# A change to a kernel

A Trainium2 kernel in raw Bass. Each change is traced through the code before it is run; then its result is given, and at the end why.

## The kernel

This version passes the check below. Parts that the changes do not touch are left out, as marked.

~~~python
from contextlib import ExitStack
import numpy as np
import concourse.bass as bass
from concourse import mybir
F32 = mybir.dt.float32
I32 = mybir.dt.int32
U32 = mybir.dt.uint32
ALU = mybir.AluOpType
ACT = mybir.ActivationFunctionType
AX_X = mybir.AxisListType.X
P = 128
EPS = 1e-5
FLT_MAX = float(np.finfo(np.float32).max)
NAN_TO_NUM_INF = 1e4
def gnn_moe_program(nc, x, src, dst, ew, conv, gate_w, gate_b, w1, b1, w2, b2, out):
    N, D = x.shape
    (E,) = src.shape
    NE, _, F = w1.shape
    H = D // P
    TILES = -(-N // P)
    TAIL = N - (TILES - 1) * P
    NPAD = TILES * P
# ... lines 23 to 37 stand in the diff
    ST = ESLOT // P
    ROW = 2 * D + 2
    FAR = 1 << 20
    assert CAP <= ESLOT
    XG = [(0, 6), (6, 12), (12, 18), (18, TILES)]
    h_dram = [nc.dram_tensor(f"h{l}", (N, D), F32, kind="Internal").ap() for l in range(2)]
    ebuf = nc.dram_tensor("expert_rows", (NE * ESLOT, ROW), F32, kind="Internal").ap()
    with ExitStack() as ctx:
        def sb(name, shape, dt=F32):
            return ctx.enter_context(nc.sbuf_tensor(name, shape, dt))
        def sem(name):
# ... lines 49 to 55 stand in the diff
        edges = aggT[:, :, :].rearrange("p h n -> p (h n)")
        GE = GROUPS * P
# ... lines 58 to 82 stand in the diff
        we1 = sb("we1", [P, 2, H, F])
        we2 = sb("we2", [P, 2, FT, D])
        be2 = sb("be2", [1, 2, D])
        st = sb("st", [P, TILES, 6])
        mv = sb("mv", [P, TILES, 2])
        sd = sb("sd", [P, TILES])
        sq = sb("sq", [P, TILES])
        rs = sb("rs", [P, TILES])
        bst = sb("bst", [P, H, NB, 6])
# ... lines 92 to 100 left out
        rank_i = sb("rank_i", [P, NE], I32)
        rank = sb("rank", [P, NE])
        base_i = sb("base_i", [P, NE], I32)
        base = sb("base", [P, NE])
# ... lines 105 to 108 left out
        tok_i = sb("tok_i", [P, TILES], I32)
        tok_f = sb("tok_f", [P, TILES])
# ... lines 111 to 113 left out
        inT = [b[:, FT * ESLOT:(FT + H) * ESLOT].rearrange("p (h s) -> p h s", h=H) for b in (xf, zf)]
        erow = [af[:, i * ST * ROW:(i + 1) * ST * ROW].rearrange("p (s r) -> p s r", s=ST) for i in range(2)]
        yv = af[:, 2 * ST * ROW:2 * ST * ROW + D]
# ... lines 117 to 123 stand in the diff
        meta_in = sem("meta_in")
        small_in = sem("small_in")
        consts = sem("consts")
        pads = sem("pads")
        tail_zero = sem("tail_zero")
        fill_ready = sem("fill_ready")
        filled = sem("filled")
        dve_chain = sem("dve_chain")
        meta_f = sem("meta_f")
        meta_rel = sem("meta_rel")
        pe_meta = sem("pe_meta")
        metaE_done = sem("metaE_done")
        var_ready = sem("var_ready")
        sqrt_done = sem("sqrt_done")
        rows_norm = sem("rows_norm")
        pe_tr = sem("pe_tr")
        tr_out = sem("tr_out")
        pe_h = sem("pe_h")
        h_out = sem("h_out")
        h_stored = sem("h_stored")
        staged = sem("staged")
        pool_go = sem("pool_go")
# ... lines 146 to 151 stand in the diff
        bvar_ready = sem("bvar_ready")
        bsqrt_done = sem("bsqrt_done")
        coef_ready = sem("coef_ready")
        y_out = sem("y_out")
        act_in = sem("act_in")
# ... lines 157 to 170 left out
        in_out = sem("in_out")
# ... lines 172 to 179 left out
        B2, G, B, BNG, BNB = range(5)
        VEC = NE * FT
        def vec(l, which, h=None):
            c = VEC + (l * 5 + which) * H
            return cols[:, c:c + H] if h is None else cols[:, c + h:c + h + 1]
# ... lines 185 to 191 stand in the diff
            xt = x[0:(TILES - 1) * P, :].rearrange("(t p) d -> p t d", p=P)
            for g, (a, b) in enumerate(XG):
                if b == TILES:
                    sp.wait_ge(tail_zero, 1)
                    sp.dma_start(rows[0:TAIL, TILES - 1, D:2 * D], x[(TILES - 1) * P:, :]).then_inc(x_in[g], 16)
                    b -= 1
                sp.dma_start(rows[:, a:b, D:2 * D], xt[:, a:b, :]).then_inc(x_in[g], 16)
            whole, rest = CHUNKS - 1 - (GROUPS - 1) * P, E - (CHUNKS - 1) * P
            sp.wait_ge(meta_zero, 4)
            for ap, to in ((src, metaI[:, 0]), (dst, metaI[:, 1]), (ew, metaF[:, 2])):
                g3, cut = (GROUPS - 1) * P * P, (CHUNKS - 1) * P
# ... lines 203 to 221 stand in the diff
                sp.dma_start(be2[:, e % 2, :], b2[e:e + 1, :]).then_inc(w_in[e % 2], 16)
            for l in range(2):
                ht = h_dram[l][0:(TILES - 1) * P, :].rearrange("(t p) d -> p t d", p=P)
                for a, b in XG:
                    sp.wait_ge(h_out, l * NP + -(-b // 2))
                    if b == TILES:
                        b -= 1
# ... lines 229 to 234 stand in the diff
            for a, b in XG:
                sp.wait_ge(x1_ready, -(-b // 2))
                if b == TILES:
                    b -= 1
                    sp.dma_start(out[b * P:, :], rows[0:TAIL, b, D:2 * D]).then_inc(x1_stored, 16)
                sp.dma_start(ot[:, a:b, :], rows[:, a:b, D:2 * D]).then_inc(x1_stored, 16)
            sp.wait_ge(dispatched, 16 * TILES)
            for e in range(NE):
                if e >= 2:
                    sp.wait_ge(y_ready, ST * (e - 1))
# ... lines 245 to 252 left out
        def _(pool):
# ... lines 254 to 260 left out
            nc.gpsimd.iota(base_i[:, :], [[ESLOT, NE]], base=0, channel_multiplier=0).then_inc(consts, 1)
            nc.gpsimd.iota(tok_i[:, :], [[P, TILES]], base=0, channel_multiplier=1).then_inc(consts, 1)
            nc.gpsimd.memset(ident[:, :], 0.0).then_inc(consts, 1)
            nc.gpsimd.memset(upper[:, :], 1.0).then_inc(consts, 1)
            nc.gpsimd.memset(ones[:, :], 1.0).then_inc(consts, 1)
            pool.wait_ge(consts, 8)
            nc.gpsimd.affine_select(out=ident[:, :], in_=ident[:, :], compare_op=ALU.not_equal, fill=1.0, base=0,
                                    pattern=[[-1, P]], channel_multiplier=1).then_inc(consts, 1)
            nc.gpsimd.affine_select(out=upper[:, :], in_=upper[:, :], compare_op=ALU.is_ge, fill=0.0, base=0,
                                    pattern=[[1, P]], channel_multiplier=-1).then_inc(consts, 1)
# ... lines 271 to 279 stand in the diff
                    for b in range(2):
                        pool.wait_ge(staged, i * 2 + (l * (BLOCKS + 1) + b + 1))
                        pool.sem_inc(pool_go, 1)
                        for k in range(BLOCK):
                            nc.gpsimd.indirect_dma_start(
# ... lines 285 to 290 stand in the diff
                    out=ebuf, out_offset=bass.IndirectOffsetOnAxis(ap=slot_i[:, t:t + 1], axis=0),
                    in_=rows[:, t, :], in_offset=None, bounds_check=NE * ESLOT - 1, oob_is_err=False,
                ).then_inc(dispatched, 16)
            pool.wait_ge(x1_stored, 16 * 5)
            for i in range(NE * ST):
                e, s = divmod(i, ST)
                pool.wait_ge(y_ready, i + 1)
                nc.gpsimd.indirect_dma_start(
                    out=out, out_offset=bass.IndirectOffsetOnAxis(ap=erow[e % 2][:, s, 2 * D:2 * D + 1].bitcast(I32), axis=0),
                    in_=yo[:, i % 4, :], in_offset=None, bounds_check=N - 1, oob_is_err=False,
                ).then_inc(y_sent[i % 4], 16)
# ... lines 302 to 317 stand in the diff
                    a = relT[:, g, :] if k == 1 else metaF[:, k, g, :]
# ... lines 319 to 372 stand in the diff
                pe.wait_ge(act_in, (NB + need) * H)
                if j >= 2:
                    pe.wait_ge(x1_ready, j - 1)
                for k in range(w):
                    for h in range(H):
# ... lines 378 to 385 stand in the diff
                    for h in range(H):
                        nc.tensor.matmul(o, aggT[:, h, (t + k) * P:(t + k + 1) * P], gw[:, h, :], start=(h == 0), stop=False)
                    mm = nc.tensor.matmul(o, ones[0:1, :], gb[:, :], start=False, stop=True)
            mm.then_inc(pe_gate, 1)
            pe.wait_ge(hot_ready, 1)
# ... lines 391 to 404 stand in the diff
                    n = e * FT + f
                    if n >= 3:
                        pe.wait_ge(hid_out, n - 2)
                    for h in range(H):
# ... lines 409 to 414 stand in the diff
                    if n >= 3:
                        pe.wait_ge(y_read, n - 2)
                    o = bank[5 + n % 3][:, 0:D]
                    for f in range(FT):
                        nc.tensor.matmul(o, hid[e % 2][:, f, s * P:(s + 1) * P], we2[:, e % 2, f, :], start=(f == 0), stop=False)
# ... lines 420 to 464 stand in the diff
                    act.wait_ge(coef_ready, 2 * l + k + 1)
                    for n in range(NB * H):
                        j, fo = divmod(n, H)
                        a = zT[:, fo, 512 * j:512 * j + WIDTH[j]]
                        if k == 0:
                            nc.scalar.activation(a, a, ACT.Relu, bias=bof[:, fo:fo + 1], scale=bsc[:, fo:fo + 1]).then_inc(y_out, 1)
                        elif l == 0:
                            nc.scalar.activation(a, a, ACT.Relu, bias=bof[:, fo:fo + 1], scale=bsc[:, fo:fo + 1]).then_inc(act_in, 1)
# ... lines 473 to 480 stand in the diff
                act.wait_ge(pe_in, e + 1)
                if e >= 2:
                    act.wait_ge(pe_y, ST * (e - 1))
                for h in range(H):
                    c = nc.scalar.copy(inT[e % 2][:, h, :], bank[h][:, :])
                c.then_inc(in_out, 1)
                for f in range(FT):
                    n = e * FT + f
                    act.wait_ge(pe_hid, n + 1)
                    nc.scalar.activation(hid[e % 2][:, f, 0:CAP], bank[2 + n % 3][:, 0:CAP], ACT.Relu,
                                         bias=expert_bias(e, f)).then_inc(hid_out, 1)
        @block.vector
        def _(dve):
            chain = [0]
            def then(ins):
# ... lines 496 to 585 stand in the diff
                    then(c)
                    nc.vector.tensor_scalar(bsd[:, :], bmv[:, :, 1], EPS, None, ALU.add).then_inc(bvar_ready, 1)
# ... lines 588 to 591 left out
                    nc.vector.tensor_tensor(bof[:, :], vec(l, (B, BNB)[k]), bms[:, :], ALU.subtract).then_inc(coef_ready, 1)
            dve.wait_ge(coef_ready, 4)
            for n in range(NB * H):
                j, fo = divmod(n, H)
# ... lines 596 to 608 left out
            def each(a):
                return a[:, :].rearrange("p (o e) -> p o e", o=1).broadcast_to([P, TILES, NE])
# ... lines 611 to 659 left out
    conv = []
# ... lines 661 to 681 left out
~~~

## The check

Each version is built for the chip and then run in the instruction-level simulator with its race detector on. The run must end, and the outputs must be finite and agree with the reference within bounds. A version can fail by a data race, a semaphore race, a deadlock, NaN or inf, wrong values, a read of memory that it has not written, or a refusal by the build. The simulator fills memory that was never written with NaN and refuses most reads of bytes that still belong to an earlier tile.

## Change 1, to the kernel above

~~~diff
--- before.py
+++ after.py
@@ -23,15 +23,18 @@
     CHUNKS = -(-E // P)
     GROUPS = -(-CHUNKS // P)
     CROSS = TILES - 1
-    SLOTS = CHUNKS + CROSS
-    BLOCK = 10
-    GROUP = 5
+    BLOCK = 8
+    GROUP = 4
     BODY = 2 * BLOCK
-    ITER = SLOTS // BODY
-    BLOCKS = SLOTS // BLOCK
-    NGROUP = SLOTS // GROUP
-    assert SLOTS % BODY == 0 and H == 2
+    ITER = CHUNKS // BODY
+    BLOCKS = CHUNKS // BLOCK
+    NGROUP = CHUNKS // GROUP
+    XGROUP = CROSS // GROUP
+    assert CROSS <= 24 and 96 + CHUNKS <= 512
+    assert CHUNKS % BODY == 0 and CROSS % GROUP == 0 and H == 2
     NB = -(-N // 512)
+    EARLY = [-(-(CHUNKS * 512 * (j + 1) // N + 10) // BODY) for j in range(NB)]
+    EARLY = [i for i in EARLY if i <= ITER - 3]
     FT = F // P
     CAP = max(1, -(-5 * N // (4 * NE)))
     ESLOT = 512
@@ -49,7 +52,7 @@
             return ctx.enter_context(nc.semaphore(name))
         rows = sb("rows", [P, TILES, ROW])
         xnT = sb("xnT", [P, H, NPAD])
-        aggT = sb("aggT", [P, H, NPAD])
+        aggT = sb("aggT", [P, H, NPAD + P])
         zT = sb("zT", [P, H, NPAD])
         msgs = sb("msgs", [P, BODY, D])
         S = sb("S", [P, 2 * GROUP, P])
@@ -58,25 +61,31 @@
         metaI = edges[:, 0:2 * GE].bitcast(I32).rearrange("p (k g e) -> p k g e", k=2, e=P)
         metaF = edges[:, 2 * GE:5 * GE].rearrange("p (k g e) -> p k g e", k=3, e=P)
         relT = edges[:, 5 * GE:6 * GE].rearrange("p (g e) -> p g e", e=P)
-        metaE = sb("metaE", [P, 3, SLOTS + BLOCK])
+        metaE = sb("metaE", [P, 3, CHUNKS + BLOCK])
+        metaX = sb("metaX", [P, 3, CROSS])
+        idx_x = sb("idx_x", [P, CROSS], I32)
         idx_now = sb("idx_now", [P, 2, BLOCK], I32)
         relw_now = sb("relw_now", [P, 2, 2, BLOCK])
-        offs = sb("offs", [1, SLOTS], I32)
+        offs_f = sb("offs_f", [1, CHUNKS])
+        offs = sb("offs", [1, CHUNKS], I32)
+        late_f = sb("late_f", [1, NB + 1])
+        late_i = sb("late_i", [1, 1], I32)
         iota_i = sb("iota_i", [P, P], I32)
         iota_f = sb("iota_f", [P, P])
         bound_i = sb("bound_i", [P, CROSS], I32)
         bound = sb("bound", [P, CROSS])
-        le_first, gt_first, pick = (
+        gt_first, pick = (
             edges[:, 6 * GE + P + k * GROUPS * CROSS:6 * GE + P + (k + 1) * GROUPS * CROSS].rearrange("p (g u) -> p g u", g=GROUPS)
-            for k in range(3))
-        t0 = sb("t0", [P, GROUPS])
-        t0n = sb("t0n", [P, GROUPS])
+            for k in range(2))
+        nfar = sb("nfar", [P, GROUPS])
         ident = sb("ident", [P, P])
         upper = sb("upper", [P, P])
         ones = sb("ones", [P, P])
         wc = sb("wc", [P, 2, 2, H, D])
         b1row = sb("b1row", [1, 2, D])
         colsrc = edges[:, 6 * GE:6 * GE + P]
+        farW = edges[:, 7 * GE:8 * GE].rearrange("p (g e) -> p g e", e=P)
+        far = edges[:, 8 * GE:9 * GE].rearrange("p (g e) -> p g e", e=P)
         cols = sb("cols", [P, P])
         gw = sb("gw", [P, H, NE])
         gb = sb("gb", [1, NE])
@@ -117,7 +126,7 @@
         ymask = af[:, 2 * ST * ROW + D:2 * ST * ROW + 2 * D]
         ya = af[:, 2 * ST * ROW + 2 * D:2 * ST * ROW + 3 * D]
         yo = msgs[:, 0:4, :]
-        fill = msgs[:, 0:3, :].rearrange("p c d -> p (c d)")[:, 0:ROW]
+        fill = zT[:, 0, 0:ROW]
         bank = [ctx.enter_context(nc.psum_tensor(f"bank{i}", [P, 512], F32)) for i in range(8)]
         x_in = [sem(f"x_in{g}") for g in range(len(XG))]
         meta_zero = sem("meta_zero")
@@ -146,6 +155,14 @@
         got = [sem(f"got{j}") for j in range(BODY)]
         s_ready = sem("s_ready")
         p_ready = sem("p_ready")
+        late_ready = sem("late_ready")
+        pe_far = sem("pe_far")
+        x_got = sem("x_got")
+        x_s = sem("x_s")
+        x_p = sem("x_p")
+        x_acc = sem("x_acc")
+        x_z = sem("x_z")
+        x_zout = sem("x_zout")
         acc_done = sem("acc_done")
         pe_z = sem("pe_z")
         z_out = sem("z_out")
@@ -185,7 +202,7 @@
         PAIRS = [(2 * j, min(2, TILES - 2 * j)) for j in range(-(-TILES // 2))]
         NP = len(PAIRS)
         WIDTH = [min(512, N - 512 * j) for j in range(NB)]
-        ACC = GROUP + SLOTS
+        ACC = GROUP + CHUNKS
         block = ctx.enter_context(nc.Block())
         @block.sync
         def _(sp):
@@ -203,19 +220,6 @@
                 sp.dma_start(to[:, 0:GROUPS - 1, :], ap[0:g3].rearrange("(g c e) -> c g e", c=P, e=P)).then_inc(meta_in, 16)
                 sp.dma_start(to[0:whole, GROUPS - 1, :], ap[g3:cut].rearrange("(c e) -> c e", e=P)).then_inc(meta_in, 16)
                 sp.dma_start(to[whole:whole + 1, GROUPS - 1, 0:rest], ap[cut:E].rearrange("(c e) -> c e", c=1)).then_inc(meta_in, 16)
-            for l in range(2):
-                for k in range(2):
-                    sp.dma_start(wc[:, l, k], conv[l]["w1" if k == 0 else "w2"].rearrange("(h p) n -> p h n", p=P)).then_inc(small_in, 16)
-                sp.dma_start(b1row[:, l, :], conv[l]["b1"].rearrange("(a n) -> a n", a=1)).then_inc(small_in, 16)
-                for k, name in enumerate(("b2", "g", "b", "bng", "bnb")):
-                    r = VEC + (l * 5 + k) * H
-                    sp.dma_start(colsrc[r:r + H, :], conv[l][name].rearrange("(h p) -> h p", p=P)).then_inc(small_in, 16)
-            sp.dma_start(colsrc[0:NE * FT, :], b1.rearrange("e (f p) -> (e f) p", p=P)).then_inc(small_in, 16)
-            sp.dma_start(gw[:, :, :], gate_w.rearrange("(h p) n -> p h n", p=P)).then_inc(small_in, 16)
-            sp.dma_start(gb[:, :], gate_b.rearrange("(a n) -> a n", a=1)).then_inc(small_in, 16)
-            sp.wait_ge(fill_ready, 2)
-            for i in range(NE * ST):
-                sp.dma_start(ebuf[i * P:(i + 1) * P, :], fill).then_inc(filled, 16)
             def load_expert(e):
                 sp.dma_start(we1[:, e % 2], w1[e].rearrange("(h p) f -> p h f", p=P)).then_inc(w_in[e % 2], 16)
                 sp.dma_start(we2[:, e % 2], w2[e].rearrange("(f p) n -> p f n", p=P)).then_inc(w_in[e % 2], 16)
@@ -229,6 +233,9 @@
                         sp.dma_start(h_dram[l][b * P:, :], rows[0:TAIL, b, 0:D]).then_inc(h_stored, 16)
                     sp.dma_start(ht[:, a:b, :], rows[:, a:b, 0:D]).then_inc(h_stored, 16)
                 if l == 0:
+                    sp.wait_ge(fill_ready, 2)
+                    for i in range(NE * ST):
+                        sp.dma_start(ebuf[i * P:(i + 1) * P, :], fill).then_inc(filled, 16)
                     load_expert(0)
                     load_expert(1)
             ot = out[0:(TILES - 1) * P, :].rearrange("(t p) d -> p t d", p=P)
@@ -271,9 +278,9 @@
             nc.gpsimd.memset(fill, 0.0).then_inc(fill_ready, 1)
             pool.wait_ge(fill_ready, 1)
             nc.gpsimd.memset(fill[:, 2 * D:2 * D + 1].bitcast(I32), FAR).then_inc(fill_ready, 1)
-            nc.gpsimd.memset(metaE[:, :, SLOTS:], 0.0).then_inc(pads, 1)
+            nc.gpsimd.memset(metaE[:, :, CHUNKS:], 0.0).then_inc(pads, 1)
             nc.gpsimd.memset(zT[:, :, N:], 0.0).then_inc(pads, 1)
-            pool.wait_ge(filled, 16 * NE * ST)
+            late = None
             for l in range(2):
                 pool.wait_ge(h_stored, 16 * 5 * (l + 1))
                 with pool.Fori(0, ITER, 1) as i:
@@ -285,6 +292,21 @@
                                 out=msgs[:, b * BLOCK + k, :], out_offset=None, in_=h_dram[l],
                                 in_offset=bass.IndirectOffsetOnAxis(ap=idx_now[:, b, k:k + 1], axis=0),
                             ).then_inc(got[b * BLOCK + k], 16)
+                if late is None:
+                    pool.wait_ge(late_ready, 1)
+                    late = pool.value_load(late_i[0:1, 0:1], min_val=0, max_val=E + NB)
+                with pool.If(late > 0):
+                    pool.wait_ge(acc_done, (l + 1) * ACC)
+                    for u in range(CROSS):
+                        if u >= BODY and u % GROUP == 0:
+                            pool.wait_ge(x_acc, l * CROSS + u - BODY + GROUP)
+                        nc.gpsimd.indirect_dma_start(
+                            out=msgs[:, u % BODY, :], out_offset=None, in_=h_dram[l],
+                            in_offset=bass.IndirectOffsetOnAxis(ap=idx_x[:, u:u + 1], axis=0),
+                        ).then_inc(x_got, 16)
+                        if u % GROUP == GROUP - 1:
+                            pool.wait_ge(x_got, 16 * (l * CROSS + u + 1))
+            pool.wait_ge(filled, 16 * NE * ST)
             pool.wait_ge(slots_ready, 1)
             for t in range(TILES):
                 nc.gpsimd.indirect_dma_start(
@@ -302,16 +324,35 @@
         @block.tensor
         def _(pe):
             pe.wait_ge(consts, 10)
-            def rows_to_T(n, col0):
-                for j, (t, w) in enumerate(PAIRS):
-                    pe.wait_ge(rows_norm, n * TILES + t + w)
-                    if j >= 2:
-                        pe.wait_ge(tr_out, n * NP + j - 1)
+            def rows_to_T(n, j):
+                t, w = PAIRS[j]
+                pe.wait_ge(rows_norm, n * TILES + t + w)
+                if j >= 2:
+                    pe.wait_ge(tr_out, n * NP + j - 1)
+                for h in range(H):
+                    for k in range(w):
+                        mm = nc.tensor.transpose(bank[6 + j % 2][:, h * 256 + k * P:h * 256 + (k + 1) * P],
+                                                 rows[:, t + k, h * P:(h + 1) * P], ident[:, :])
+                mm.then_inc(pe_tr, 1)
+            def h_rows(l, j):
+                t, w = PAIRS[j]
+                if l == 0:
+                    pe.wait_ge(tr_out, j + 1)
+                else:
+                    pe.wait_ge(act_in, min(NB, -(-(t + w) * P // 512)) * H)
+                if j >= 2:
+                    pe.wait_ge(h_out, l * NP + j - 1)
+                for k in range(w):
+                    o = bank[4 + j % 2][:, k * D:(k + 1) * D]
                     for h in range(H):
-                        for k in range(w):
-                            mm = nc.tensor.transpose(bank[col0 + j % 2][:, h * 256 + k * P:h * 256 + (k + 1) * P],
-                                                     rows[:, t + k, h * P:(h + 1) * P], ident[:, :])
-                    mm.then_inc(pe_tr, 1)
+                        nc.tensor.matmul(o, (xnT, zT)[l][:, h, (t + k) * P:(t + k + 1) * P], wc[:, l, 0, h, :], start=(h == 0), stop=False)
+                    mm = nc.tensor.matmul(o, ones[0:1, :], b1row[:, l, :], start=False, stop=True)
+                mm.then_inc(pe_h, 1)
+            def z_block(j, fo, b):
+                for h in range(H):
+                    mm = nc.tensor.matmul(bank[b][:, 0:WIDTH[j]], wc[:, l, 1, h, fo * P:(fo + 1) * P],
+                                          aggT[:, h, 512 * j:512 * j + WIDTH[j]], start=(h == 0), stop=(h == H - 1))
+                return mm
             pe.wait_ge(meta_rel, 1)
             for k in range(3):
                 for g in range(GROUPS):
@@ -319,54 +360,74 @@
                     mm = nc.tensor.transpose(bank[k][:, g * P:(g + 1) * P], a, ident[:, :])
             for k in range(3):
                 for g in range(GROUPS):
-                    mm = nc.tensor.matmul(bank[3][:, k * 32:k * 32 + CROSS], metaF[:, k, g, :], pick[:, g, :],
+                    a = farW[:, g, :] if k == 2 else metaF[:, k, g, :]
+                    mm = nc.tensor.matmul(bank[3][:, k * 32:k * 32 + CROSS], a, pick[:, g, :],
                                           start=(g == 0), stop=(g == GROUPS - 1))
             for g in range(GROUPS):
-                mm = nc.tensor.matmul(bank[4][0:1, g * P:(g + 1) * P], t0n[:, g:g + 1], ident[:, :], start=True, stop=True)
+                nc.tensor.matmul(bank[3][0:1, 24:25], nfar[:, g:g + 1], ones[:, 0:1], start=(g == 0), stop=(g == GROUPS - 1))
+            for g in range(GROUPS):
+                nc.tensor.matmul(bank[3][0:1, 96 + g * P:min(96 + (g + 1) * P, 512)], metaF[:, 1, g, 0:1], ident[:, 0:min(P, CHUNKS - g * P)], start=True, stop=True)
             pe.wait_ge(small_in, 16 * 19)
-            mm = nc.tensor.transpose(bank[5][:, 0:P], colsrc, ident[:, :])
-            mm.then_inc(pe_meta, 1)
-            rows_to_T(0, 6)
+            nc.tensor.transpose(bank[5][:, 0:P], colsrc, ident[:, :]).then_inc(pe_meta, 1)
+            for j in range(NP + 2):
+                if j < NP:
+                    rows_to_T(0, j)
+                if j == 2:
+                    pe.wait_ge(metaE_done, 4)
+                if j >= 2:
+                    h_rows(0, j - 2)
+            late = None
             for l in range(2):
-                srcT = xnT if l == 0 else zT
-                for j, (t, w) in enumerate(PAIRS):
-                    if l == 0:
-                        pe.wait_ge(tr_out, j + 1)
-                    else:
-                        pe.wait_ge(act_in, min(NB, (t + w) * P // 512 + 1 if ((t + w) * P) % 512 else (t + w) * P // 512) * H)
-                    if j >= 2:
-                        pe.wait_ge(h_out, l * NP + j - 1)
-                    if j == 0:
-                        pe.wait_ge(metaE_done, 5)
-                    for k in range(w):
-                        o = bank[j % 2][:, k * D:(k + 1) * D]
-                        for h in range(H):
-                            nc.tensor.matmul(o, srcT[:, h, (t + k) * P:(t + k + 1) * P], wc[:, l, 0, h, :], start=(h == 0), stop=False)
-                        mm = nc.tensor.matmul(o, ones[0:1, :], b1row[:, l, :], start=False, stop=True)
-                    mm.then_inc(pe_h, 1)
-                pe.wait_ge(h_out, (l + 1) * NP)
-                with pe.Fori(0, ITER, 1) as i:
-                    for q in range(4):
-                        pe.wait_ge(s_ready, i * 4 + (l * (NGROUP + 1) + q + 1))
-                        pe.wait_ge(acc_done, i * (4 * GROUP) + (l * ACC + q * GROUP))
+                if l:
+                    for j in range(NP):
+                        h_rows(1, j)
+                for n, (a, b) in enumerate(zip([0] + EARLY, EARLY + [ITER])):
+                    with pe.Fori(a, b, 1) as i:
+                        for q in range(4):
+                            pe.wait_ge(s_ready, i * 4 + (l * (NGROUP + 1) + q + 1))
+                            pe.wait_ge(acc_done, i * (4 * GROUP) + (l * ACC + q * GROUP))
+                            for k in range(GROUP):
+                                j = q * GROUP + k
+                                pe.wait_ge(got[j], i * 16 + 16 * (l * ITER + 1))
+                                o = bank[2 * (q % 2) + k // 2]
+                                for h in range(H):
+                                    mm = nc.tensor.matmul(o[:, (k % 2) * 256 + h * P:(k % 2) * 256 + (h + 1) * P],
+                                                          msgs[:, j, h * P:(h + 1) * P], S[:, (q % 2) * GROUP + k, :],
+                                                          start=True, stop=True)
+                            mm.then_inc(p_ready, 1)
+                    if b < ITER:
+                        pe.wait_ge(acc_done, l * ACC + GROUP + b * BODY)
+                        for fo in range(H):
+                            if n >= 2:
+                                pe.wait_ge(z_out, l * NB * H + (n - 2) * H + fo + 1)
+                            z_block(n, fo, 4 + (n * H + fo) % 4).then_inc(pe_z, 1)
+                if late is None:
+                    pe.wait_ge(late_ready, 1)
+                    late = pe.value_load(late_i[0:1, 0:1], min_val=0, max_val=E + NB)
+                pe.wait_ge(acc_done, (l + 1) * ACC)
+                with pe.If(late > 0):
+                    for g in range(XGROUP):
+                        pe.wait_ge(x_s, l * XGROUP + g + 1)
+                        pe.wait_ge(x_got, 16 * (l * CROSS + (g + 1) * GROUP))
+                        if g:
+                            pe.wait_ge(x_acc, l * CROSS + g * GROUP)
                         for k in range(GROUP):
-                            j = q * GROUP + k
-                            pe.wait_ge(got[j], i * 16 + 16 * (l * ITER + 1))
-                            o = bank[3 * (q % 2) + k // 2]
+                            u = g * GROUP + k
                             for h in range(H):
-                                mm = nc.tensor.matmul(o[:, (k % 2) * 256 + h * P:(k % 2) * 256 + (h + 1) * P],
-                                                      msgs[:, j, h * P:(h + 1) * P], S[:, (q % 2) * GROUP + k, :],
-                                                      start=True, stop=True)
-                        mm.then_inc(p_ready, 1)
-                pe.wait_ge(acc_done, (l + 1) * ACC)
-                for n in range(NB * H):
-                    j, fo = divmod(n, H)
-                    if n >= 8:
-                        pe.wait_ge(z_out, l * NB * H + n - 7)
-                    for h in range(H):
-                        mm = nc.tensor.matmul(bank[n % 8][:, 0:WIDTH[j]], wc[:, l, 1, h, fo * P:(fo + 1) * P],
-                                              aggT[:, h, 512 * j:512 * j + WIDTH[j]], start=(h == 0), stop=(h == H - 1))
-                    mm.then_inc(pe_z, 1)
+                                mm = nc.tensor.matmul(bank[k // 2][:, (k % 2) * 256 + h * P:(k % 2) * 256 + (h + 1) * P],
+                                                      msgs[:, u % BODY, h * P:(h + 1) * P], S[:, k, :], start=True, stop=True)
+                        mm.then_inc(x_p, 1)
+                    pe.wait_ge(x_acc, (l + 1) * CROSS)
+                    pe.wait_ge(z_out, l * NB * H + len(EARLY) * H)
+                    for n in range(len(EARLY) * H):
+                        if n:
+                            pe.wait_ge(x_zout, l * len(EARLY) * H + n)
+                        z_block(n // H, n % H, 4).then_inc(x_z, 1)
+                    pe.wait_ge(x_zout, (l + 1) * len(EARLY) * H)
+                for n in range(len(EARLY) * H, NB * H):
+                    if n >= 4:
+                        pe.wait_ge(z_out, l * NB * H + n - 3)
+                    z_block(n // H, n % H, 4 + n % 4).then_inc(pe_z, 1)
                 pe.wait_ge(z_out, (l + 1) * NB * H)
             for j, (t, w) in enumerate(PAIRS):
                 need = min(NB, -(-(t + w) * P // 512))
@@ -378,8 +439,13 @@
                         mm = nc.tensor.transpose(bank[j % 2][:, k * D + h * P:k * D + (h + 1) * P],
                                                  zT[:, h, (t + k) * P:(t + k + 1) * P], ident[:, :])
                 mm.then_inc(pe_back, 1)
-            rows_to_T(1, 6)
-            for j, (t, w) in enumerate(PAIRS):
+            for j in range(NP + 2):
+                if j < NP:
+                    rows_to_T(1, j)
+                if j < 2:
+                    continue
+                j -= 2
+                t, w = PAIRS[j]
                 pe.wait_ge(tr_out, NP + j + 1)
                 for k in range(w):
                     o = bank[2][:, (t + k) * NE:(t + k + 1) * NE]
@@ -391,14 +457,14 @@
             hots = hot[:, :, :].rearrange("p t e -> p (t e)")
             nc.tensor.matmul(bank[3][:, 0:TILES * NE], upper[:, :], hots, start=True, stop=True)
             nc.tensor.matmul(bank[4][:, 0:TILES * NE], ones[:, :], hots, start=True, stop=True).then_inc(pe_rank, 1)
-            for e in range(NE):
+            def expert_in(e):
                 pe.wait_ge(erow_in[e % 2], 16 * (e // 2 + 1))
-                if e >= 1:
-                    pe.wait_ge(in_out, e)
                 for h in range(H):
                     for s in range(ST):
                         mm = nc.tensor.transpose(bank[h][:, s * P:(s + 1) * P], erow[e % 2][:, s, h * P:(h + 1) * P], ident[:, :])
                 mm.then_inc(pe_in, 1)
+            expert_in(0)
+            for e in range(NE):
                 pe.wait_ge(in_out, e + 1)
                 pe.wait_ge(w_in[e % 2], 48 * (e // 2 + 1))
                 for f in range(FT):
@@ -409,6 +475,8 @@
                         mm = nc.tensor.matmul(bank[2 + n % 3][:, 0:CAP], we1[:, e % 2, h, f * P:(f + 1) * P], inT[e % 2][:, h, 0:CAP],
                                               start=(h == 0), stop=(h == H - 1))
                     mm.then_inc(pe_hid, 1)
+                if e + 1 < NE:
+                    expert_in(e + 1)
                 pe.wait_ge(hid_out, (e + 1) * FT)
                 for s in range(ST):
                     n = e * ST + s
@@ -420,45 +488,91 @@
                     nc.tensor.matmul(o, ones[0:1, :], be2[:, e % 2, :], start=False, stop=True).then_inc(pe_y, 1)
         @block.scalar
         def _(act):
-            def layernorm_sqrt(n):
-                act.wait_ge(var_ready, n + 1)
-                nc.scalar.activation(sq[:, :], sd[:, :], ACT.Sqrt).then_inc(sqrt_done, 1)
-            def T_out(n, to, col0):
-                for j, (t, w) in enumerate(PAIRS):
-                    act.wait_ge(pe_tr, n * NP + j + 1)
-                    nc.scalar.copy(to[:, :, t * P:(t + w) * P],
-                                   bank[col0 + j % 2][:, :].rearrange("p (h n) -> p h n", h=H)[:, :, 0:w * P]).then_inc(tr_out, 1)
+            def layernorm_sqrt(n, g):
+                a, b = XG[g]
+                act.wait_ge(var_ready, n * len(XG) + g + 1)
+                nc.scalar.activation(sq[:, a:b], sd[:, a:b], ACT.Sqrt).then_inc(sqrt_done, 1)
+            def T_out(n, to, j):
+                t, w = PAIRS[j]
+                act.wait_ge(pe_tr, n * NP + j + 1)
+                nc.scalar.copy(to[:, :, t * P:(t + w) * P],
+                               bank[6 + j % 2][:, :].rearrange("p (h n) -> p h n", h=H)[:, :, 0:w * P]).then_inc(tr_out, 1)
+            def h_rows_out(l, j):
+                t, w = PAIRS[j]
+                act.wait_ge(pe_h, l * NP + j + 1)
+                nc.scalar.activation(rows[:, t:t + w, 0:D], bank[4 + j % 2][:, 0:w * D].rearrange("p (t d) -> p t d", t=w),
+                                     ACT.Relu).then_inc(h_out, 1)
+            def z_out_block(j, fo, b):
+                return nc.scalar.activation(zT[:, fo, 512 * j:512 * j + WIDTH[j]], bank[b][:, 0:WIDTH[j]], ACT.Identity,
+                                            bias=vec(l, B2, fo))
+            def norm_pairs(n, each):
+                layernorm_sqrt(n, 0)
+                for g in range(len(XG)):
+                    if g + 1 < len(XG):
+                        layernorm_sqrt(n, g + 1)
+                    for j in range(XG[g][0] // 2, -(-XG[g][1] // 2)):
+                        each(j)
             def stage(b, c0):
                 nc.scalar.copy(idx_now[:, b, :], metaE[:, 0, bass.ds(c0, BLOCK)])
                 nc.scalar.copy(relw_now[:, b, :, :], metaE[:, 1:3, bass.ds(c0, BLOCK)]).then_inc(staged, 1)
+            act.wait_ge(meta_zero, 4)
+            for l in range(2):
+                for k in range(2):
+                    act.dma_start(wc[:, l, k], conv[l]["w1" if k == 0 else "w2"].rearrange("(h p) n -> p h n", p=P)).then_inc(small_in, 16)
+                act.dma_start(b1row[:, l, :], conv[l]["b1"].rearrange("(a n) -> a n", a=1)).then_inc(small_in, 16)
+                for k, name in enumerate(("b2", "g", "b", "bng", "bnb")):
+                    r = VEC + (l * 5 + k) * H
+                    act.dma_start(colsrc[r:r + H, :], conv[l][name].rearrange("(h p) -> h p", p=P)).then_inc(small_in, 16)
+            act.dma_start(colsrc[0:NE * FT, :], b1.rearrange("e (f p) -> (e f) p", p=P)).then_inc(small_in, 16)
+            act.dma_start(gw[:, :, :], gate_w.rearrange("(h p) n -> p h n", p=P)).then_inc(small_in, 16)
+            act.dma_start(gb[:, :], gate_b.rearrange("(a n) -> a n", a=1)).then_inc(small_in, 16)
             act.wait_ge(meta_in, 16 * 9)
             nc.scalar.copy(metaF[:, 0:2], metaI[:, :]).then_inc(meta_f, 1)
-            layernorm_sqrt(0)
-            act.wait_ge(pe_meta, 1)
-            act.wait_ge(pads, 2)
-            for k in range(3):
-                nc.scalar.copy(metaE[:, k, 0:CHUNKS], bank[k][:, 0:CHUNKS]).then_inc(metaE_done, 1)
-            nc.scalar.copy(cols[:, :], bank[5][:, 0:P]).then_inc(metaE_done, 1)
-            T_out(0, xnT, 6)
+            def first_pair(j):
+                if j == 0:
+                    act.wait_ge(pe_meta, 1)
+                    act.wait_ge(pads, 2)
+                    for k in range(3):
+                        nc.scalar.copy(metaE[:, k, 0:CHUNKS], bank[k][:, 0:CHUNKS]).then_inc(metaE_done, 1)
+                    nc.scalar.copy(cols[:, :], bank[5][:, 0:P]).then_inc(metaE_done, 1)
+                T_out(0, xnT, j)
+                if j >= 2:
+                    h_rows_out(0, j - 2)
+            norm_pairs(0, first_pair)
+            h_rows_out(0, NP - 2)
+            h_rows_out(0, NP - 1)
+            late = None
             for l in range(2):
-                for j, (t, w) in enumerate(PAIRS):
-                    act.wait_ge(pe_h, l * NP + j + 1)
-                    nc.scalar.activation(rows[:, t:t + w, 0:D], bank[j % 2][:, 0:w * D].rearrange("p (t d) -> p t d", t=w),
-                                         ACT.Relu).then_inc(h_out, 1)
+                if l:
+                    for j in range(NP):
+                        h_rows_out(1, j)
                 act.wait_ge(metaE_done, 5)
                 stage(0, 0)
                 stage(1, BLOCK)
-                with act.Fori(0, ITER - 1, 1) as i:
-                    for b in range(2):
-                        act.wait_ge(acc_done, i * BODY + (l * ACC + GROUP + (b + 1) * BLOCK))
-                        stage(b, i * BODY + (b + 2) * BLOCK)
+                ends = [e + 1 for e in EARLY]
+                for n, (a, b) in enumerate(zip([0] + ends, ends + [ITER - 1])):
+                    with act.Fori(a, b, 1) as i:
+                        for k in range(2):
+                            act.wait_ge(acc_done, i * BODY + (l * ACC + GROUP + (k + 1) * BLOCK))
+                            stage(k, i * BODY + (k + 2) * BLOCK)
+                    if n < len(EARLY):
+                        if n == 0 and l == 0:
+                            act.wait_ge(filled, 16 * NE * ST)
+                        for fo in range(H):
+                            act.wait_ge(pe_z, l * NB * H + n * H + fo + 1)
+                            z_out_block(n, fo, 4 + (n * H + fo) % 4).then_inc(z_out, 1)
                 act.wait_ge(acc_done, l * ACC + GROUP + (BLOCKS - 1) * BLOCK)
-                stage(0, SLOTS)
-                for n in range(NB * H):
-                    j, fo = divmod(n, H)
+                stage(0, CHUNKS)
+                if late is None:
+                    act.wait_ge(late_ready, 1)
+                    late = act.value_load(late_i[0:1, 0:1], min_val=0, max_val=E + NB)
+                with act.If(late > 0):
+                    for n in range(len(EARLY) * H):
+                        act.wait_ge(x_z, l * len(EARLY) * H + n + 1)
+                        z_out_block(n // H, n % H, 4).then_inc(x_zout, 1)
+                for n in range(len(EARLY) * H, NB * H):
                     act.wait_ge(pe_z, l * NB * H + n + 1)
-                    nc.scalar.activation(zT[:, fo, 512 * j:512 * j + WIDTH[j]], bank[n % 8][:, 0:WIDTH[j]], ACT.Identity,
-                                         bias=vec(l, B2, fo)).then_inc(z_out, 1)
+                    z_out_block(n // H, n % H, 4 + n % 4).then_inc(z_out, 1)
                 for k in range(2):
                     act.wait_ge(bvar_ready, 2 * l + k + 1)
                     nc.scalar.activation(bsq[:, :], bsd[:, :], ACT.Sqrt).then_inc(bsqrt_done, 1)
@@ -473,8 +587,7 @@
                         else:
                             act.wait_ge(res_mul, n + 1)
                             nc.scalar.activation(a, a, ACT.Relu, bias=bof[:, fo:fo + 1]).then_inc(act_in, 1)
-            layernorm_sqrt(1)
-            T_out(1, aggT, 6)
+            norm_pairs(1, lambda j: T_out(1, aggT, j))
             act.wait_ge(lg_ready, 1)
             nc.scalar.activation(ex[:, :, :], lg[:, :, :], ACT.Exp).then_inc(exp_done, 1)
             for e in range(NE):
@@ -496,90 +609,130 @@
                 chain[0] += 1
                 ins.then_inc(dve_chain, 1)
                 dve.wait_ge(dve_chain, chain[0])
-            def layernorm(n, arrived):
-                for t in range(TILES):
-                    arrived(t)
-                    c = nc.vector.bn_stats(st[:, t, :], rows[:, t, D:2 * D])
+            def layernorm(n, arrived, between=lambda: None):
+                def normed(g):
+                    a, b = XG[g]
+                    dve.wait_ge(sqrt_done, n * len(XG) + g + 1)
+                    then(nc.vector.reciprocal(rs[:, a:b], sq[:, a:b]))
+                    for t in range(a, b):
+                        nc.vector.tensor_scalar(rows[:, t, 0:D], rows[:, t, D:2 * D], mv[:, t, 0:1], rs[:, t:t + 1],
+                                                ALU.subtract, ALU.mult).then_inc(rows_norm, 1)
+                for g, (a, b) in enumerate(XG):
+                    for t in range(a, b):
+                        arrived(t)
+                        c = nc.vector.bn_stats(st[:, t, :], rows[:, t, D:2 * D])
+                    then(c)
+                    for t in range(a, b):
+                        c = nc.vector.bn_aggr(mv[:, t, :], st[:, t, :])
+                    then(c)
+                    nc.vector.tensor_scalar(sd[:, a:b], mv[:, a:b, 1], EPS, None, ALU.add).then_inc(var_ready, 1)
+                    if g == 0:
+                        between()
+                    else:
+                        normed(g - 1)
+                normed(len(XG) - 1)
+            nc.vector.memset(rows[:, TILES - 1, D:2 * D], 0.0).then_inc(tail_zero, 1)
+            def edges_prepared():
+                dve.wait_ge(consts, 10)
+                nc.vector.tensor_copy(iota_f[:, :], iota_i[:, :])
+                nc.vector.tensor_copy(rank[:, :], rank_i[:, :])
+                nc.vector.tensor_copy(base[:, :], base_i[:, :])
+                nc.vector.tensor_copy(tok_f[:, :], tok_i[:, :])
+                nc.vector.tensor_copy(rows[:, :, 2 * D].bitcast(I32), tok_i[:, :])
+                then(nc.vector.tensor_copy(bound[:, :], bound_i[:, :]))
+                dve.wait_ge(meta_f, 1)
+                for g in range(GROUPS):
+                    nc.vector.tensor_scalar(gt_first[:, g, :], bound[:, :], metaF[:, 1, g, 0:1], None, ALU.is_gt)
+                    c = nc.vector.tensor_scalar(relT[:, g, :], metaF[:, 1, g, :], metaF[:, 1, g, 0:1], None, ALU.subtract)
                 then(c)
-                for t in range(TILES):
-                    c = nc.vector.bn_aggr(mv[:, t, :], st[:, t, :])
-                then(c)
-                nc.vector.tensor_scalar(sd[:, :], mv[:, :, 1], EPS, None, ALU.add).then_inc(var_ready, 1)
-                dve.wait_ge(sqrt_done, n + 1)
-                then(nc.vector.reciprocal(rs[:, :], sq[:, :]))
-                for t in range(TILES):
-                    nc.vector.tensor_scalar(rows[:, t, 0:D], rows[:, t, D:2 * D], mv[:, t, 0:1], rs[:, t:t + 1],
-                                            ALU.subtract, ALU.mult).then_inc(rows_norm, 1)
-            nc.vector.memset(rows[:, TILES - 1, D:2 * D], 0.0).then_inc(tail_zero, 1)
-            dve.wait_ge(consts, 10)
-            nc.vector.tensor_copy(iota_f[:, :], iota_i[:, :])
-            nc.vector.tensor_copy(rank[:, :], rank_i[:, :])
-            nc.vector.tensor_copy(base[:, :], base_i[:, :])
-            nc.vector.tensor_copy(tok_f[:, :], tok_i[:, :])
-            nc.vector.tensor_copy(rows[:, :, 2 * D].bitcast(I32), tok_i[:, :])
-            then(nc.vector.tensor_copy(bound[:, :], bound_i[:, :]))
-            dve.wait_ge(meta_f, 1)
-            for g in range(GROUPS):
-                nc.vector.tensor_scalar(le_first[:, g, :], bound[:, :], metaF[:, 1, g, 0:1], None, ALU.is_le)
-                c = nc.vector.tensor_scalar(gt_first[:, g, :], bound[:, :], metaF[:, 1, g, 0:1], None, ALU.is_gt)
-            then(c)
-            for g in range(GROUPS):
-                nc.vector.scalar_tensor_tensor(out=pick[:, g, :], in0=bound[:, :], scalar=metaF[:, 1, g, P - 1:P],
-                                               in1=gt_first[:, g, :], op0=ALU.is_le, op1=ALU.mult)
-            then(nc.vector.tensor_reduce(t0[:, :], le_first[:, :, :], AX_X, ALU.add))
-            then(nc.vector.tensor_scalar(t0n[:, :], t0[:, :], float(P), None, ALU.mult))
-            for g in range(GROUPS):
-                c = nc.vector.tensor_scalar(relT[:, g, :], metaF[:, 1, g, :], t0n[:, g:g + 1], None, ALU.subtract)
-            c.then_inc(meta_rel, 1)
-            seen = [0]
+                for g in range(GROUPS):
+                    nc.vector.scalar_tensor_tensor(out=pick[:, g, :], in0=bound[:, :], scalar=metaF[:, 1, g, P - 1:P],
+                                                   in1=gt_first[:, g, :], op0=ALU.is_le, op1=ALU.mult)
+                nc.vector.tensor_scalar(farW, metaF[:, 2], 0.0, None, ALU.not_equal)
+                then(nc.vector.tensor_scalar(far, relT, float(P), None, ALU.is_ge))
+                then(nc.vector.tensor_tensor(farW, farW, far, ALU.mult))
+                then(nc.vector.tensor_reduce(nfar[:, :], farW, AX_X, ALU.add))
+                nc.vector.tensor_tensor(farW, metaF[:, 2], far, ALU.mult).then_inc(meta_rel, 1)
             def x_arrived(t):
                 g = next(g for g, (a, b) in enumerate(XG) if a <= t < b)
                 if XG[g][0] == t:
                     dve.wait_ge(x_in[g], 32 if XG[g][1] == TILES else 16)
-            layernorm(0, x_arrived)
+            layernorm(0, x_arrived, edges_prepared)
             dve.wait_ge(pe_meta, 1)
             dve.wait_ge(metaE_done, 4)
-            dve.wait_ge(pads, 2)
-            nc.vector.tensor_copy(metaE[:, 0, CHUNKS:SLOTS], bank[3][:, 0:CROSS])
-            nc.vector.tensor_tensor(metaE[:, 1, CHUNKS:SLOTS], bank[3][:, 32:32 + CROSS], bound[:, :], ALU.subtract)
-            nc.vector.tensor_copy(metaE[:, 2, CHUNKS:SLOTS], bank[3][:, 64:64 + CROSS])
-            nc.vector.tensor_copy(offs[:, 0:CHUNKS], bank[4][0:1, 0:CHUNKS])
-            nc.vector.tensor_copy(offs[:, CHUNKS:], bound[0:1, :]).then_inc(metaE_done, 1)
+            nc.vector.tensor_copy(idx_x[:, :], bank[3][:, 0:CROSS])
+            nc.vector.tensor_tensor(metaX[:, 1, :], bank[3][:, 32:32 + CROSS], bound[:, :], ALU.subtract)
+            nc.vector.tensor_copy(metaX[:, 2, :], bank[3][:, 64:64 + CROSS])
+            nc.vector.tensor_copy(late_f[:, NB:], bank[3][0:1, 24:25])
+            nc.vector.tensor_copy(offs[:, :], bank[3][0:1, 96:96 + CHUNKS])
+            nc.vector.tensor_copy(offs_f[:, :], bank[3][0:1, 96:96 + CHUNKS]).then_inc(metaE_done, 1)
+            dve.wait_ge(metaE_done, 5)
+            nc.vector.memset(late_f[:, len(EARLY):NB], 0.0)
+            for j, i in enumerate(EARLY):
+                c = nc.vector.tensor_scalar(late_f[:, j:j + 1], offs_f[:, i * BODY:i * BODY + 1], 512.0 * (j + 1), None, ALU.is_lt)
+            then(c)
+            then(nc.vector.tensor_reduce(late_f[:, 0:1], late_f[:, :], AX_X, ALU.add))
+            nc.vector.tensor_copy(late_i[:, :], late_f[:, 0:1]).then_inc(late_ready, 1)
+            dve.wait_ge(late_ready, 1)
+            late = dve.value_load(late_i[0:1, 0:1], min_val=0, max_val=E + NB)
             def build_S(half, q):
                 b, c0 = (q // 2) % 2, (q % 2) * GROUP
                 for k in range(GROUP):
                     c = nc.vector.tensor_scalar(S[:, half * GROUP + k, :], iota_f[:, :], relw_now[:, b, 0, c0 + k:c0 + k + 1],
                                                 relw_now[:, b, 1, c0 + k:c0 + k + 1], ALU.is_equal, ALU.mult)
                 c.then_inc(s_ready, 1)
+            def stats(j, fo):
+                return nc.vector.bn_stats(bst[:, fo, j, :], zT[:, fo, 512 * j:512 * j + WIDTH[j]])
             for l in range(2):
                 if l:
                     dve.wait_ge(pe_z, l * NB * H)
                 nc.vector.memset(aggT[:, :, :], 0.0).then_inc(acc_done, GROUP)
                 dve.wait_ge(staged, l * (BLOCKS + 1) + 1)
                 build_S(0, 0)
-                with dve.Fori(0, ITER, 1) as i:
-                    for q in range(4):
-                        dve.wait_ge(p_ready, i * 4 + (l * NGROUP + q))
-                        if q % 2:
-                            dve.wait_ge(staged, i * 2 + (l * (BLOCKS + 1) + (q + 1) // 2 + 1))
-                        build_S((q + 1) % 2, q + 1)
-                        _, at = nc.values_load_multi_w_load_instructions(
-                            offs[0:1, bass.ds(i * BODY + q * GROUP, GROUP)], engines=[mybir.EngineType.DVE],
-                            min_val=0, max_val=NPAD - P, skip_runtime_bounds_check_because="multiples of 128 counted from the tiles")
-                        dve.wait_ge(p_ready, i * 4 + (l * NGROUP + q + 1))
+                ends = [e + 2 for e in EARLY]
+                for n, (a, b) in enumerate(zip([0] + ends, ends + [ITER])):
+                    with dve.Fori(a, b, 1) as i:
+                        for q in range(4):
+                            dve.wait_ge(p_ready, i * 4 + (l * NGROUP + q))
+                            if q % 2:
+                                dve.wait_ge(staged, i * 2 + (l * (BLOCKS + 1) + (q + 1) // 2 + 1))
+                            build_S((q + 1) % 2, q + 1)
+                            _, at = nc.values_load_multi_w_load_instructions(
+                                offs[0:1, bass.ds(i * BODY + q * GROUP, GROUP)], engines=[mybir.EngineType.DVE],
+                                min_val=0, max_val=N - 1, skip_runtime_bounds_check_because="dst lies in [0, N)")
+                            dve.wait_ge(p_ready, i * 4 + (l * NGROUP + q + 1))
+                            for k in range(GROUP):
+                                dve.wait_ge(acc_done, i * BODY + (l * ACC + GROUP + q * GROUP + k))
+                                a = aggT[:, :, bass.ds(at[k], P)]
+                                o = bank[2 * (q % 2) + k // 2][:, (k % 2) * 256:(k % 2 + 1) * 256].rearrange("p (h n) -> p h n", h=H)
+                                nc.vector.tensor_tensor(a, a, o, ALU.add).then_inc(acc_done, 1)
+                    if n < len(EARLY):
+                        for fo in range(H):
+                            dve.wait_ge(z_out, l * NB * H + n * H + fo + 1)
+                            stats(n, fo)
+                with dve.If(late > 0):
+                    dve.wait_ge(acc_done, (l + 1) * ACC)
+                    for g in range(XGROUP):
+                        if g:
+                            dve.wait_ge(x_p, l * XGROUP + g)
                         for k in range(GROUP):
-                            dve.wait_ge(acc_done, i * BODY + (l * ACC + GROUP + q * GROUP + k))
-                            a = aggT[:, :, bass.ds(at[k], P)]
-                            o = bank[3 * (q % 2) + k // 2][:, (k % 2) * 256:(k % 2 + 1) * 256].rearrange("p (h n) -> p h n", h=H)
-                            nc.vector.tensor_tensor(a, a, o, ALU.add).then_inc(acc_done, 1)
+                            u = g * GROUP + k
+                            c = nc.vector.tensor_scalar(S[:, k, :], iota_f[:, :], metaX[:, 1, u:u + 1], metaX[:, 2, u:u + 1],
+                                                        ALU.is_equal, ALU.mult)
+                        c.then_inc(x_s, 1)
+                        dve.wait_ge(x_p, l * XGROUP + g + 1)
+                        for k in range(GROUP):
+                            u = g * GROUP + k
+                            a = aggT[:, :, (u + 1) * P:(u + 2) * P]
+                            o = bank[k // 2][:, (k % 2) * 256:(k % 2 + 1) * 256].rearrange("p (h n) -> p h n", h=H)
+                            nc.vector.tensor_tensor(a, a, o, ALU.add).then_inc(x_acc, 1)
+                    for n in range(len(EARLY) * H):
+                        dve.wait_ge(x_zout, l * len(EARLY) * H + n + 1)
+                        stats(n // H, n % H)
                 for k in range(2):
-                    for n in range(NB * H):
-                        j, fo = divmod(n, H)
-                        if k == 0:
-                            dve.wait_ge(z_out, l * NB * H + n + 1)
-                        else:
-                            dve.wait_ge(y_out, l * NB * H + n + 1)
-                        c = nc.vector.bn_stats(bst[:, fo, j, :], zT[:, fo, 512 * j:512 * j + WIDTH[j]])
+                    for n in range(0 if k else len(EARLY) * H, NB * H):
+                        dve.wait_ge(y_out if k else z_out, l * NB * H + n + 1)
+                        c = stats(n // H, n % H)
                     then(c)
                     for fo in range(H):
                         c = nc.vector.bn_aggr(bmv[:, fo, :], bst[:, fo, :, :].rearrange("p j s -> p (j s)"))
~~~

### Trace

1. Hunks in order.
 - Constants: BLOCK 8, GROUP 4, BODY 16, slots are CHUNKS only, EARLY list added.
 - Buffers: aggT gains P columns; msgs and S shrink; metaX, idx_x, offs_f, late_f, late_i, nfar, farW, far are new; `fill` moves from msgs to zT.
 - Semaphores: late_ready and the x_* set; pe_far is unused.
 - sync: small loads leave for ACT; ebuf fills move behind layer 0's h stores.
 - pool: `filled` wait moves to before dispatch; conditional gathers added.
 - tensor: transposes and h rows interleave (banks 6/7, 4/5); accumulation uses banks 0..3; early z blocks use 4..7; expert_in(e+1) moves earlier.
 - scalar and vector: grouped layernorm, split loops, early z_out and statistics, late branch.

2. Sizes. Old assert: (CHUNKS+CROSS) % 20 == 0. New: CHUNKS % 16 == 0, CROSS % 4 == 0, CROSS <= 24, CHUNKS <= 416. `96 + g*P:min(96+(g+1)*P,512)` needs width min(P, CHUNKS-g*P). CHUNKS=416, CROSS=24 meets all: 440 % 20 = 0, and g=3 gives 480:512 against 32 columns. This is the set the code appears written for: TILES 25, NB 7, GROUPS 4, ITER 26, NP 13. A CHUNKS such as 320 would mismatch widths; the inputs are not printed, so a small doubt remains.

3. Scratch in `edges`: GE=512, capacity 2*(3200+128)=6656. gt_first/pick end at 3072+128+192=3392, below farW at 3584; far ends at 4608. farW is written whole from metaF[:,2], whose DMA is covered by meta_f after meta_in. The far chain is separated by `then`, and meta_rel is on the last write. Closed.

4. Bank 3: CROSS columns at 0, 32, 64; nfar at 24; offs at 96..511. Does start=True of a later group spoil an earlier one? The Trainium skill's PSUM page says it clears bits, not data, and the earlier groups are finished. DVE reads follow pe_meta and finish before build_S raises s_ready, so the main loop cannot overwrite bank 3 early.

5. Windows: relT is dst minus the chunk's first dst; rel in 0..127 matches iota, and rel >= 128 matches nothing and goes through farW. Offset at most N-1, end at most N+127 <= NPAD+P. A boundary is picked by one sorted chunk only, and dst-bound selects one tile. Padding entries carry weight zero. Sums are preserved, given the destination sorting the old crossing scheme already relied on.

6. Startup order. ACT: meta_f, sqrt0, sqrt1, then pairs. DVE: stats g0, var_ready 1, edges_prepared (needs meta_f, already given), stats g1, var_ready 2, normed(0) needing sqrt_done 1. PE gives pe_meta after meta_rel and small_in = 16*(8+8+3)=304=16*19. ACT issues those loads before waiting on meta_in. PE j=2 waits metaE_done 4, given in first_pair(0), before bank 5 is reused. h_rows(jj) waits h_out jj-1, and ACT runs h_rows_out(jj) after T_out(jj+2). No cycle.

7. Removed wait `h_out (l+1)*NP`: could z_block hit bank 4 while ACT still reads h? PE first waits got; the gathers wait h_stored, whose DMAs wait h_out. That chain closes it.

8. Main loop. PE waits acc_done 16i+4q: GROUP plus groups through 4i+q-2, so the same bank pair (q-2) is drained. staged per layer: 2+2*25+1=53=BLOCKS+1. ACT's last loop stage reads columns 408..415; stage(0,416) reads the zeroed pad. At i=25, q=3 DVE waits 53: met.

9. Split points. For N=3100: EARLY = 5, 10, 14, 18, 23 (27 is dropped). PE runs 0..4, waits acc_done for 80 chunks, issues z. ACT runs stages i=0..5; i=5 needs PE iteration 5, and PE issued z without waiting for ACT. Then ACT drains z. DVE iteration 6, q=3 wants staged 15, which is ACT's i=6 first stage, needing q=1 of iteration 6, pe_z and, in layer 0, `filled`. DVE then waits z_out. At 23: ACT ends at 24, DVE at 25, and ITER-3 leaves room. No deadlock.

10. Does PE's early read of aggT collide with DVE adds? Block j reads columns below 512(j+1); later chunks write from their first dst up. At least 10 chunks (1280 edges) of margin against a spread near 115 for uniform dst keeps them disjoint. If that failed the late branch would repair values; whether it is needed rests on the inputs.

11. z banks: n=2 uses 4,5 after z_out of block 0. Tail n=10 uses bank 6, last used by index 6, and waits z_out 7. l=1: aggT memset waits pe_z 14. h_rows(1) follows z_out 14, so banks 4,5 are free.

12. `fill` in zT: columns 0..513. Readers are the ebuf DMAs after fill_ready 2. The first zT writer is ACT's block 0, behind `act.wait_ge(filled, ...)`, guarded by n==0, l==0, with EARLY non-empty. Pads touch only N onward. sp issues the fills right after h stores, with no dependence on ACT's z. Pool waits filled before dispatch. Closed.

13. late flag: memset covers 5..6, compares 0..4, nfar in 7. The reduce and copy are chained, and every engine that branches waits late_ready. All four engines branch on the same value, so x_* counts agree per layer whether taken or skipped.

14. Layernorm 1 works on groups; PE finishes all pe_back before rows_to_T(1), and DVE's x arrivals need only PE's back transposes. Experts: expert_in(e+1) reuses banks 0,1 after in_out e+1. Its erow load needs y_ready ST*e, from experts up to e-1, already issued.

15. Space: msgs saves 4 KiB and S 1 KiB against 1 KiB more in aggT plus small rows, so the total falls.

16. The riskiest access is the early z read of aggT between the adds, held apart from the earlier ones by acc_done at `GROUP + b * BODY` and from the later ones by p_ready, with the +10 chunk margin for the values. No fault was found; a pass is expected.

Verdict before the run: it passes the check (chance of passing: 83 in 100).

### Result

The version passed the check.

## Why change 1 passed

A near version failed with a data race:

~~~text
RaceCondition: Single-core race (core 0)
READ(zT) without proper synchronization with prior op WRITE(zT) which is Pool instruction #23, but this READ is only synchronized with Pool instructions through #22.
Prior Instruction I-218 :  PL Memset out=[dt.float32@zT_set+3125:[[6400, 128], [3200, 2], [1, 75]]] mode=Const constant=0  update:S[pads]++1
Current Instruction I-1699 :  PE Matmult wait:S[h_out]>=24 out=[dt.float32@bank4_set:[[512, 128], [1, 256]]] in=[dt.float32@wc_set+1024:[[2048, 128], [1, 256]], dt.float32@zT_set+3072:[[6400, 128], [1, 128]]] start_tensor_calc=True stop_tensor_calc=False tile_size=(128, 128) tile_position=(0, 0) 
~~~

From that version to this one:

~~~diff
--- before.py
+++ after.py
@@ -532,5 +532,5 @@
                 if j == 0:
                     act.wait_ge(pe_meta, 1)
-                    act.wait_ge(pads, 1)
+                    act.wait_ge(pads, 2)
                     for k in range(3):
                         nc.scalar.copy(metaE[:, k, 0:CHUNKS], bank[k][:, 0:CHUNKS]).then_inc(metaE_done, 1)
~~~

The change deletes DVE's `dve.wait_ge(pads, 2)`, and PE has no `pads` wait of its own. What remains is ACT's `act.wait_ge(pads, 2)` in `first_pair`. It stands before the copies that raise `metaE_done`, and PE passes `pe.wait_ge(metaE_done, 4)` before its first `h_rows`. That chain orders Pool's `memset(zT[:, :, N:], 0.0)` before every later PE read of zT.

The near version waited for 1. That covers only the earlier memset of metaE's padding, "through #22"; the zT memset is #23. The message gives N = 3125: 75 columns from 3125 in rows of 3200. The reader is layer 1's last `h_rows`: j = 12 waits `h_out` for 13 + 12 - 1 = 24 and reads columns 3072 to 3199, of which no activation writes the last 75. The rule comes from the message: a read must be synchronized with the instruction that wrote the bytes, and a count met by an earlier increment does not do that.

The second delicate place, the early `z_block` between the adds, passed in this run. It waits for `l * ACC + GROUP + b * BODY`, and the formula leaves more than 9 chunks beyond the expected position.

On a chip. No chip run of this version is shown, and a pass in the simulator leaves that open.

The trace in hindsight. The forecast was right, but the trace missed the line that the near version isolates. Step 8 says stage(0,416) "reads the zeroed pad" and step 12 says "Pads touch only N onward"; neither closes the order of the zT memset before PE's reads, and the removed DVE wait is not listed.

Step 9 is false for this run: "For N=3100: EARLY = 5, 10, 14, 18, 23". N is 3125. With the inferred CHUNKS = 416, the fifth entry is ceil((340 + 10) / 16) = 22, so "At 23: ACT ends at 24, DVE at 25" becomes 22, 23 and 24. The deadlock argument survives.

Steps 2 and 10 rested on a guess at CHUNKS and at the destination spread. The pass settles both doubts for the tested inputs only; other destination distributions are not run.

To carry over. When a change removes or moves waits on a semaphore that several memsets raise in turn, check for each later reader, including one on another engine a layer later, that it is still synchronized with the exact memset whose bytes it reads.
